# A change to a kernel

A Trainium2 kernel in raw Bass. Each change is traced through the code before it is run; then its result is given, and at the end why.

## The inputs

From the reference program:

~~~python
kernel_name = 'mk_cond_resid_d1_seqx_r2_4bcdfd'
_drawn_inputs = setup_inputs
def setup_inputs(seed: int=0):
    np.random.seed(seed)
    _w = jnp.asarray
    def _rec_inputs():
        import jax
        import jax.numpy as jnp
        _rk = jax.random.key(seed)
        x = 4.136e-05 + 0.9999 * jax.random.normal(jax.random.fold_in(_rk, 1), (32, 512, 512), jnp.float32)
        _lenS = 512 - jax.random.randint(jax.random.fold_in(_rk, 7), (32,), 0, max(1, 512 // 4) + 1, jnp.int32)
        _lenS2 = 512 - jax.random.randint(jax.random.fold_in(_rk, 8), (32,), 0, max(1, 512 // 4) + 1, jnp.int32)
        cond_1024 = -0.00608245 + 1.00131 * jax.random.normal(jax.random.fold_in(_rk, 11), (32, 512), jnp.float32)
        return (x, cond_1024)
    x, cond_1024 = _rec_inputs()
    def _L0_cond_setup():
        import jax, jax.numpy as jnp
        import numpy as np
        B, T, D_IN, V_IN, E = (64, 128, 512, 512, 512)
        key = jax.random.key(seed)
        ks = jax.random.split(key, 16)
        s = 0.01
        return {'video': jax.random.normal(ks[0], (B, V_IN), jnp.float32), 'seq': jax.random.normal(ks[1], (B, T, D_IN), jnp.float32), 'W_z': jax.random.normal(ks[2], (D_IN, E), jnp.float32) * s, 'U_z': jax.random.normal(ks[3], (E, E), jnp.float32) * s, 'C_z': jax.random.normal(ks[4], (V_IN, E), jnp.float32) * s, 'b_z': jnp.zeros((E,), jnp.float32), 'W_r': jax.random.normal(ks[5], (D_IN, E), jnp.float32) * s, 'U_r': jax.random.normal(ks[6], (E, E), jnp.float32) * s, 'C_r': jax.random.normal(ks[7], (V_IN, E), jnp.float32) * s, 'b_r': jnp.zeros((E,), jnp.float32), 'W': jax.random.normal(ks[8], (D_IN, E), jnp.float32) * s, 'U': jax.random.normal(ks[9], (E, E), jnp.float32) * s, 'C': jax.random.normal(ks[10], (V_IN, E), jnp.float32) * s, 'b': jnp.zeros((E,), jnp.float32)}
    _L0_cond_all = _L0_cond_setup()
    _L0_cond_in = {k: v for k, v in _L0_cond_all.items() if k in ('W_z', 'U_z', 'C_z', 'b_z', 'W_r', 'U_r', 'C_r', 'b_r', 'W', 'U', 'C', 'b')}
    del _L0_cond_all
    return {'x': x, 'cond_1024': cond_1024, 'L0_cond_W_z': _L0_cond_in['W_z'], 'L0_cond_U_z': _L0_cond_in['U_z'], 'L0_cond_C_z': _L0_cond_in['C_z'], 'L0_cond_b_z': _L0_cond_in['b_z'], 'L0_cond_W_r': _L0_cond_in['W_r'], 'L0_cond_U_r': _L0_cond_in['U_r'], 'L0_cond_C_r': _L0_cond_in['C_r'], 'L0_cond_b_r': _L0_cond_in['b_r'], 'L0_cond_W': _L0_cond_in['W'], 'L0_cond_U': _L0_cond_in['U'], 'L0_cond_C': _L0_cond_in['C'], 'L0_cond_b': _L0_cond_in['b']}
def setup_inputs(seed=0):
    import zlib
    import numpy as np
    out = dict(_drawn_inputs(seed))
    spreads = {'L0_cond_b_z': (0.0, 0.8), 'L0_cond_b_r': (0.0, 0.8), 'L0_cond_b': (0.0, 0.1)}
    factors = {'L0_cond_W_z': 3.823,
     'L0_cond_U_z': 8.0,
     'L0_cond_C_z': 4.656,
     'L0_cond_W_r': 8.0,
     'L0_cond_U_r': 8.0,
     'L0_cond_C_r': 8.0}
    for name, (base, spread) in spreads.items():
        noise = np.random.default_rng([zlib.crc32(name.encode()), seed]).standard_normal(out[name].shape)
        drawn = base * np.exp(spread * noise) if base else spread * noise
        out[name] = jnp.asarray(drawn.astype(out[name].dtype))
    for name, factor in factors.items():
        out[name] = (out[name] * factor).astype(out[name].dtype)
    return out
~~~

## The kernel

This version passes the check below.

~~~python
import concourse.bass as bass
from concourse import mybir
from contextlib import ExitStack
def conditioned_gru_residual_kernel(nc, x, cond, W_z, U_z, C_z, b_z, W_r, U_r, C_r, b_r, W_h, U_h, C_h, b_h, out):
    f32, f16, bf16, i32 = mybir.dt.float32, mybir.dt.float16, mybir.dt.bfloat16, mybir.dt.int32
    ALU, ACT, AX = mybir.AluOpType, mybir.ActivationFunctionType, mybir.AxisListType
    B, T, D = x.shape
    E = U_z.shape[1]
    P = 128
    J = P // B
    Q = P // B
    N = E // J
    G = 3
    R, Z, C = 0, 1, 2
    BANK = 512
    SET = 4
    BLOCK = 8
    BODY = 8
    BUFS = 4
    OUTS = 2
    STEPS = BLOCK * BODY
    PASSES = T // STEPS
    SLOTS = 4
    HALVES = 2
    PARTS = ((0, 0), (0, 1), (1, 0))
    GROUPS = Q * len(PARTS)
    BEFORE_C = 3
    POW = 14
    LEAST = 2.0 ** -60
    SETS = T // SET
    TOTAL_STEP, POWER_STEP, UP_STEP, DOWN_STEP = 0, 1, 2, 2
    SUM_STEP, WHOLE_STEP, HIGH_STEP, LOW_STEP, TURN_AHEAD = 1, 2, 3, 0, 3
    UZ = G
    SPLITS = (UZ, R, Z, C)
    assert D == E and J * N == E and Q * B == N and T % STEPS == 0
    x_rows = x.rearrange("b (n t) (j e) -> n j b t e", t=BLOCK, j=J)
    out_rows = out.rearrange("b (n t) (j e) -> n j b t e", t=BLOCK, j=J)
    ctx = ExitStack()
    with ctx:
        def sb(name, shape, dt=f32):
            return ctx.enter_context(nc.sbuf_tensor(name, shape, dt))
        def sem(name):
            return ctx.enter_context(nc.semaphore(name))
        u = sb("u", [P, G, Q, E])
        w_stage = sb("w_stage", [P, G, Q, E])
        w = [sb(n, [P, G, Q, E], f16) for n in ("w_hi", "w_lo")]
        uz = [sb(n, [P, Q, E], f16) for n in ("uz_hi", "uz_lo")]
        h_hi, h_lo = sb("h_hi", [P, N], f16), sb("h_lo", [P, N], f16)
        z_up, z_down, z_minus = sb("z_up", [P, 1]), sb("z_down", [P, 1]), sb("z_minus", [P, 1])
        c_w = sb("c_w", [P, G, Q, E])
        x_nat = [sb(f"x_nat{n}", [P, BLOCK, N]) for n in range(BUFS)]
        result = [sb(f"result{n}", [P, BLOCK, N]) for n in range(OUTS)]
        x_abs = sb("x_abs", [P, SET * N], bf16)
        x_sum = sb("x_sum", [P, 3])
        x_pow, x_up, x_down = ([sb(f"{n}{k}", [P, c]) for k in range(2)] for n, c in (("x_pow", 1), ("x_up", 1), ("x_down", G)))
        x_whole = sb("x_whole", [P, SET * N])
        x_parts = [sb(f"x_parts{k}", [P, SET * N, 2], f16) for k in range(2)]
        x_t = sb("x_t", [P, SET, N, 2], f16)
        row_sum, all_sum = sb("row_sum", [P, B]), sb("all_sum", [P, B])
        w_top, w_pow, w_up, w_down = (sb(n, [P, G + 1]) for n in ("w_top", "w_pow", "w_up", "w_down"))
        state = sb("state", [P, SLOTS, N])
        h_t = sb("h_t", [P, N])
        reset = sb("reset", [P, N])
        reset_t = sb("reset_t", [P, N])
        gate_r, gate_z, gate_c = sb("gate_r", [P, N]), sb("gate_z", [P, N]), sb("gate_c", [P, N])
        keep, kept, taken = sb("keep", [P, N]), sb("kept", [P, N]), sb("taken", [P, N])
        cond_nat = sb("cond_nat", [P, N])
        cond_t = sb("cond_t", [P, N])
        bias = sb("bias", [P, G, N])
        base = sb("base", [P, G, N])
        zeros = sb("zeros", [P, BANK], f16)
        banks = [ctx.enter_context(nc.psum_tensor(f"banks{k}", [P, G, BANK], f32)) for k in range(2)]
        p_bank = [ctx.enter_context(nc.psum_tensor(f"p_bank{k}", [P, BANK], f32)) for k in range(2)]
        def cell(k, g):
            return banks[k][:, g, 0:N]
        s_state_zero, s_zeros = sem("s_state_zero"), sem("s_zeros")
        s_cond_in, s_bias_in = sem("s_cond_in"), sem("s_bias_in")
        s_c_in, s_w_in, s_u_in = ([sem(f"{n}{g}") for g in range(G)] for n in ("s_c_in", "s_w_in", "s_u_in"))
        s_cond_t, s_base_mm, s_base, s_bits = sem("s_cond_t"), sem("s_base_mm"), sem("s_base"), sem("s_bits")
        x_in = [sem(f"x_in{n}") for n in range(BUFS)]
        result_out = [sem(f"result_out{n}") for n in range(OUTS)]
        s_row_sum, s_all_sum = sem("s_row_sum"), sem("s_all_sum")
        s_w_top, s_w_total, s_w_link, s_w_up, s_w_hi, s_w_lo = (
            sem(n) for n in ("s_w_top", "s_w_total", "s_w_link", "s_w_up", "s_w_hi", "s_w_lo"))
        h_hi_ready, h_lo_ready, s_z_scale = sem("h_hi_ready"), sem("h_lo_ready"), sem("s_z_scale")
        x_whole_ready, x_down_ready = sem("x_whole_ready"), sem("x_down_ready")
        x_summed, x_totaled, x_link, x_scaled = sem("x_summed"), sem("x_totaled"), sem("x_link"), sem("x_scaled")
        x_hi_ready, x_lo_ready, x_t_ready = sem("x_hi_ready"), sem("x_lo_ready"), sem("x_t_ready")
        seeded, projected = sem("seeded"), sem("projected")
        r_mm, z_mm, c_mm = sem("r_mm"), sem("z_mm"), sem("c_mm")
        r_gate, z_keep, z_gate, c_gate = sem("r_gate"), sem("z_keep"), sem("z_gate"), sem("c_gate")
        reset_ready, reset_t_ready = sem("reset_ready"), sem("reset_t_ready")
        kept_ready, taken_ready = sem("kept_ready"), sem("taken_ready")
        h_ready, h_t_ready, out_ready = sem("h_ready"), sem("h_t_ready"), sem("out_ready")
        def stage_of(g):
            return u[:, Z] if g == UZ else w_stage[:, g]
        def split_of(g, part_):
            return uz[part_][:] if g == UZ else w[part_][:, g]
        def half(a):
            return slice(N // HALVES * a, N // HALVES * (a + 1))
        def part(j):
            return slice(B * j, B * (j + 1))
        def cols(c):
            return slice(N * c, N * (c + 1))
        block = ctx.enter_context(nc.Block())
        @block.sync
        def _(sp):
            def load_x(n, j):
                for p in range(J):
                    sp.dma_start(x_nat[j][part(p)], x_rows[n, p]).then_inc(x_in[j], 16)
            def load_weights(tile, source, done):
                rows = source.rearrange("(j q s) e -> j s q e", j=J, q=Q)
                for p in range(J):
                    sp.dma_start(tile[part(p)], rows[p]).then_inc(done, 16)
            for p in range(J):
                sp.dma_start(cond_nat[part(p)], cond[:, cols(p)]).then_inc(s_cond_in, 16)
            for g, b in enumerate((b_r, b_z, b_h)):
                for p in range(J):
                    sp.dma_start(bias[part(p), g], b[cols(p)].unsqueeze(0).to_broadcast([B, N])).then_inc(s_bias_in, 16)
            for n in range(BUFS):
                load_x(n, n)
            for g, c in enumerate((C_r, C_z, C_h)):
                load_weights(c_w[:, g], c, s_c_in[g])
            load_weights(u[:, Z], U_z, s_u_in[Z])
            for g, m in enumerate((W_r, W_z, W_h)):
                load_weights(w_stage[:, g], m, s_w_in[g])
            load_weights(u[:, R], U_r, s_u_in[R])
            load_weights(u[:, C], U_h, s_u_in[C])
            def block_of_steps(i, j, last):
                n = i * BODY + j
                sp.wait_ge(out_ready, BLOCK * (n + 1) if last else sp.snap(BLOCK * n + BLOCK))
                if not (last and j >= BODY - BUFS):
                    load_x(n + BUFS, j % BUFS)
                for p in range(J):
                    sp.dma_start(out_rows[n, p], result[j % OUTS][part(p)]).then_inc(result_out[j % OUTS], 16)
            with nc.Fori(0, PASSES - 1, engines=[sp.engine], hint_back_edge=True) as i:
                for j in range(BODY):
                    block_of_steps(i, j, False)
            for j in range(BODY):
                block_of_steps(PASSES - 1, j, True)
            for n in range(OUTS):
                sp.wait_ge(result_out[n], 16 * J * (T // BLOCK // OUTS))
        @block.gpsimd
        def _(pool):
            nc.gpsimd.memset(state[:], 0.0).then_inc(s_state_zero, 1)
            nc.gpsimd.memset(h_t[:], 0.0).then_inc(s_state_zero, 1)
            nc.gpsimd.memset(zeros[:], 0.0).then_inc(s_zeros, 1)
            nc.gpsimd.memset(all_sum[:], 1.0).then_inc(s_all_sum, 1)
            nc.gpsimd.memset(row_sum[:], 0.0).then_inc(s_row_sum, 1)
            for p in range(J):
                pool.wait_ge(s_row_sum, p + 1)
                nc.gpsimd.affine_select(out=row_sum[:], in_=row_sum[:], compare_op=ALU.not_equal, fill=1.0, base=-B * p,
                                        pattern=[[-1, B]], channel_multiplier=1).then_inc(s_row_sum, 1)
            pool.wait_ge(s_state_zero, 2)
            pool.sem_inc(h_t_ready, HALVES)
            def rest_of_x(k, sets):
                pool.wait_ge(x_hi_ready, sets)
                nc.gpsimd.tensor_tensor(x_parts[k][:, :, 1], x_whole[:], x_parts[k][:, :, 0], ALU.subtract)\
                    .then_inc(x_lo_ready, 1)
            rest_of_x(0, 1)
            def step(i, tt, first, last):
                s = i * STEPS + tt
                j, t = divmod(tt, BLOCK)
                m = tt // SET + 1
                now = s + 1 if first or last else pool.snap(s + 1)
                pool.wait_ge(z_keep, now)
                nc.gpsimd.tensor_tensor(kept[:], keep[:], state[:, (tt - 1) % SLOTS], ALU.mult).then_inc(kept_ready, 1)
                if tt % SET == LOW_STEP and not (last and m == STEPS // SET):
                    sets = i * (STEPS // SET) + (m + 1)
                    rest_of_x(m % 2, sets if first or last else pool.snap(sets))
                o = j % OUTS
                if t == 0 and (j >= OUTS or not first):
                    pool.wait_ge(result_out[o], 16 * J * (i * (BODY // OUTS) + j // OUTS))
                pool.wait_ge(h_ready, HALVES * (s + 1) if first or last else pool.snap(HALVES * s + HALVES))
                nc.gpsimd.tensor_tensor(result[o][:, t], x_nat[j % BUFS][:, t], state[:, tt % SLOTS], ALU.add)\
                    .then_inc(out_ready, 1)
            for tt in range(STEPS):
                step(0, tt, True, False)
            with nc.Fori(1, PASSES - 1, engines=[pool.engine], hint_back_edge=True) as i:
                for tt in range(STEPS):
                    step(i, tt, False, False)
            for tt in range(STEPS):
                step(PASSES - 1, tt, False, True)
        @block.tensor
        def _(pe):
            def product(out, turned, weights, first=False, halves=None):
                for q in range(Q):
                    if halves is not None and q % (Q // HALVES) == 0:
                        pe.wait_ge(*halves[q * HALVES // Q])
                    for j in range(J):
                        last = nc.tensor.matmul(out[part(j)], turned[:, part(q)], weights[:, q, cols(j)],
                                                start=first and q == 0, stop=q == Q - 1, skip_group_check=True)
                return last
            def project(k, c, g0, g1):
                for f in range(g0, g1):
                    q, (a, b) = f // len(PARTS), PARTS[f % len(PARTS)]
                    for j in range(J):
                        last = nc.tensor.matmul(p_bank[k][part(j), 0:G * N], x_t[:, c, part(q), a],
                                                w[b][:, :, q, cols(j)], start=f == 0, stop=f == GROUPS - 1,
                                                skip_group_check=True)
                    if f == GROUPS - 1:
                        last.then_inc(projected, 1)
            def total(out, ones, of):
                for j in range(J):
                    last = nc.tensor.matmul(out[part(j)], ones[:], of, start=True, stop=True, skip_group_check=True)
                return last
            def total_x(k, c, of, sets):
                pe.wait_ge(x_summed, sets)
                total(p_bank[k][:, G * N + c:G * N + c + 1], row_sum, x_sum[:, of:of + 1]).then_inc(x_totaled, 1)
            def update_product(out, now):
                pe.wait_ge(h_hi_ready, now)
                for a, b in PARTS:
                    if a == 1:
                        pe.wait_ge(h_lo_ready, now)
                    for q in range(Q):
                        for j in range(J):
                            last = nc.tensor.matmul(out[part(j)], (h_hi, h_lo)[a][:, part(q)], uz[b][:, q, cols(j)],
                                                    start=False, stop=q == Q - 1, skip_group_check=True)
                return last
            pe.wait_ge(s_row_sum, J + 1)
            for m in range(2):
                total_x(1, m, 1 + m, m + 1)
            pe.wait_ge(s_cond_t, 1)
            for g in range(G):
                pe.wait_ge(s_c_in[g], 16 * J)
                product(cell(1, g), cond_t, c_w[:, g], first=True).then_inc(s_base_mm, 1)
            pe.wait_ge(s_zeros, 1)
            pe.wait_ge(s_base, G)
            for k in range(2):
                for g in range(G):
                    nc.tensor.matmul(banks[k][:, g], zeros[:, 0:P], zeros[:], start=True, stop=True).then_inc(s_bits, 1)
            pe.wait_ge(s_all_sum, 1)
            for m, g in enumerate(SPLITS):
                pe.wait_ge(s_w_top, m + 1)
                total(p_bank[0][:, G * N + 2 + g:G * N + 3 + g], all_sum, w_top[:, g:g + 1]).then_inc(s_w_total, 1)
                pe.wait_ge(s_w_up, m + 1)
            pe.wait_ge(s_w_hi, G + 1)
            pe.wait_ge(s_w_lo, G + 1)
            for s in range(2):
                pe.wait_ge(x_t_ready, s + 1)
                project(s, s, 0, GROUPS)
            for g in range(G):
                pe.wait_ge(s_u_in[g], 16 * J)
            def step(m, c, last):
                s = m * SET + c
                k = c % 2
                fill = not (last and s >= T - 2)
                def count(v):
                    return v if last else pe.snap(v)
                now = count(s + 1)
                halves = [count(HALVES * s + (a + 1)) for a in range(HALVES)]
                pe.wait_ge(seeded, now)
                product(cell(k, R), h_t, u[:, R], halves=[(h_t_ready, a) for a in halves]).then_inc(r_mm, 1)
                update_product(cell(k, Z), now).then_inc(z_mm, 1)
                if fill:
                    if c == TOTAL_STEP and not (last and m >= SETS - 2):
                        total_x(TOTAL_STEP % 2, 0, 0, count(m + 3))
                    pe.wait_ge(x_t_ready, count(s + 3))
                    project(k, (c + 2) % SET, 0, BEFORE_C)
                product(cell(k, C), reset_t, u[:, C], halves=[(reset_t_ready, a) for a in halves]).then_inc(c_mm, 1)
                if fill:
                    project(k, (c + 2) % SET, BEFORE_C, GROUPS)
            with pe.Fori(0, SETS - 2) as m:
                for c in range(SET):
                    step(m, c, False)
            for m in range(SETS - 2, SETS):
                for c in range(SET):
                    step(m, c, True)
        @block.scalar
        def _(act):
            def set_of(m):
                return x_nat[m // 2 % BUFS][:, m % 2 * SET:(m % 2 + 1) * SET]
            def sum_x(m, c):
                nc.scalar.activation(x_abs[:], set_of(m), ACT.Abs, accum_out=x_sum[:, c:c + 1]).then_inc(x_summed, 1)
            def whole_x(m):
                nc.scalar.activation(x_whole[:], set_of(m), ACT.Copy, scale=x_up[m % 2][:]).then_inc(x_whole_ready, 1)
            def high_x(m):
                nc.scalar.activation(x_parts[m % 2][:, :, 0], set_of(m), ACT.Copy, scale=x_up[m % 2][:])\
                    .then_inc(x_hi_ready, 1)
            act.wait_ge(x_in[0], 16 * J)
            sum_x(0, 1)
            act.wait_ge(x_summed, 1)
            sum_x(1, 2)
            act.wait_ge(x_scaled, 1)
            whole_x(0)
            high_x(0)
            act.wait_ge(x_in[1], 16 * J)
            act.wait_ge(x_summed, 2)
            sum_x(2, 0)
            act.wait_ge(x_scaled, 2)
            act.wait_ge(x_lo_ready, 1)
            whole_x(1)
            high_x(1)
            for m, g in enumerate(SPLITS):
                act.wait_ge(s_w_up, m + 1)
                nc.scalar.activation(split_of(g, 0), stage_of(g), ACT.Copy, scale=w_up[:, g:g + 1]).then_inc(s_w_hi, 1)
            act.wait_ge(s_z_scale, 1)
            def step(i, tt, last):
                s = i * STEPS + tt
                k = tt % 2
                now = s + 1 if last else act.snap(s + 1)
                act.wait_ge(h_t_ready, HALVES * (s + 1) if last else act.snap(HALVES * s + HALVES))
                nc.scalar.activation(h_hi[:], h_t[:], ACT.Copy, scale=2.0 ** POW).then_inc(h_hi_ready, 1)
                act.wait_ge(r_mm, now)
                nc.scalar.activation(gate_r[:], cell(k, R), ACT.Sigmoid).then_inc(r_gate, 1)
                act.wait_ge(z_mm, now)
                nc.scalar.activation(keep[:], cell(k, Z), ACT.Sigmoid, scale=z_minus[:]).then_inc(z_keep, 1)
                nc.scalar.activation(gate_z[:], cell(k, Z), ACT.Sigmoid, scale=z_down[:]).then_inc(z_gate, 1)
                act.wait_ge(c_mm, now)
                nc.scalar.activation(gate_c[:], cell(k, C), ACT.Tanh).then_inc(c_gate, 1)
                def count(v):
                    return v if last else act.snap(v)
                def more(sets):
                    return not (last and tt // SET + sets >= STEPS // SET)
                m, t = divmod(tt, SET)
                now_m = i * (STEPS // SET) + m
                if t == SUM_STEP and more(3):
                    act.wait_ge(x_totaled, count(now_m + 3))
                    if (m + 3) % 2 == 0:
                        b, u_ = divmod((m + 3) // 2, BUFS)
                        act.wait_ge(x_in[u_], count(16 * J * (i * (BODY // BUFS) + b + 1)))
                    sum_x(m + 3, 0)
                if t == WHOLE_STEP and more(2):
                    act.wait_ge(x_scaled, count(now_m + 3))
                    act.wait_ge(x_lo_ready, count(now_m + 2))
                    whole_x(m + 2)
                if t == HIGH_STEP and more(2):
                    act.wait_ge(x_t_ready, count(SET * (now_m + 1)))
                    high_x(m + 2)
            with nc.Fori(0, PASSES - 1, engines=[act.engine], hint_back_edge=True) as i:
                for tt in range(STEPS):
                    step(i, tt, False)
            for tt in range(STEPS):
                step(PASSES - 1, tt, True)
        @block.vector
        def _(dve):
            V = nc.vector
            links = [0]
            def link(op):
                op.then_inc(s_w_link, 1)
                links[0] += 1
                dve.wait_ge(s_w_link, links[0])
            def up_of(out, power, pow_=POW):
                return V.tensor_scalar(out.bitcast(i32), power.bitcast(i32), -1.0, float((254 + pow_) << 23),
                                       ALU.mult, ALU.add)
            def exponent_of(out, power):
                return V.tensor_scalar(out.bitcast(i32), power.bitcast(i32), 0x7F800000, None, ALU.bitwise_and)
            def power_x(k, total, m, count):
                dve.wait_ge(x_totaled, count(m + 1))
                exponent_of(x_pow[k][:], total).then_inc(x_link, 1)
            def up_x(k, m, count):
                dve.wait_ge(x_link, count(2 * m + 1))
                V.tensor_scalar(x_pow[k][:], x_pow[k][:], LEAST, None, ALU.max).then_inc(x_link, 1)
                dve.wait_ge(x_link, count(2 * m + 2))
                up_of(x_up[k][:], x_pow[k][:]).then_inc(x_scaled, 1)
            def scale_down(k):
                V.tensor_scalar(x_down[k][:], w_down[:, 0:G], x_pow[k][:], None, ALU.mult).then_inc(x_down_ready, 1)
            def turn_x(k, c, sets):
                dve.wait_ge(x_lo_ready, sets)
                V.transpose(x_t[:, c].rearrange("p n a -> p (n a)").bitcast(i32),
                            x_parts[k][:, cols(c)].rearrange("p n a -> p (n a)").bitcast(i32)).then_inc(x_t_ready, 1)
            def seed(k, d, gates):
                for g in gates:
                    last = V.scalar_tensor_tensor(cell(k, g), p_bank[k][:, cols(g)], x_down[d][:, g:g + 1], base[:, g],
                                                  ALU.mult, ALU.add)
                    if g == C:
                        last.then_inc(seeded, 1)
            def top_of_w(m):
                g = SPLITS[m]
                dve.wait_ge((s_u_in[Z] if g == UZ else s_w_in[g]), 16 * J)
                V.tensor_reduce(w_top[:, g:g + 1], stage_of(g), AX.XY, ALU.max, apply_absolute_value=True)\
                    .then_inc(s_w_top, 1)
                dve.wait_ge(s_w_total, m + 1)
                power = w_pow[:, g:g + 1]
                link(V.tensor_copy(power, p_bank[0][:, G * N + 2 + g:G * N + 3 + g]))
                link(exponent_of(power, power))
                link(V.tensor_scalar(power, power, LEAST, None, ALU.max))
                up_of(w_up[:, g:g + 1], power).then_inc(s_w_up, 1)
                link(V.tensor_scalar(w_down[:, g:g + 1], power, 2.0 ** (-2 * POW), None, ALU.mult))
            def rest_of_w(m):
                g = SPLITS[m]
                dve.wait_ge(s_w_hi, m + 1)
                flat = [t.rearrange("p q e -> p (q e)") for t in (split_of(g, 1), stage_of(g), split_of(g, 0))]
                V.scalar_tensor_tensor(flat[0], flat[1], w_up[:, g:g + 1], flat[2], ALU.mult, ALU.subtract)\
                    .then_inc(s_w_lo, 1)
            def scales_of_z():
                link(V.tensor_copy(z_down[:], w_down[:, UZ:UZ + 1]))
                link(V.tensor_scalar(z_minus[:], z_down[:], -1.0, None, ALU.mult))
                link(up_of(z_up[:], w_pow[:, UZ:UZ + 1], 2 * POW))
                link(V.tensor_scalar(base[:, Z], base[:, Z], z_up[:], None, ALU.mult))
                dve.sem_inc(s_z_scale, 1)
            dve.wait_ge(s_cond_in, 16 * J)
            V.transpose(cond_t[:], cond_nat[:]).then_inc(s_cond_t, 1)
            dve.wait_ge(x_totaled, 2)
            for m in range(2):
                power_x(m, p_bank[1][:, G * N + m:G * N + m + 1], m, int)
                up_x(m, m, int)
            for c in range(TURN_AHEAD):
                turn_x(0, c, 1)
            dve.wait_ge(s_bias_in, 16 * J * G)
            for g in range(G):
                dve.wait_ge(s_base_mm, g + 1)
                V.tensor_tensor(base[:, g], cell(1, g), bias[:, g], ALU.add).then_inc(s_base, 1)
            dve.wait_ge(s_base, G)
            top_of_w(0)
            scales_of_z()
            for m in range(1, G + 1):
                top_of_w(m)
                rest_of_w(m - 1)
            rest_of_w(G)
            link(V.tensor_scalar(w_down[:, Z:Z + 1], w_down[:, Z:Z + 1], z_up[:], None, ALU.mult))
            scale_down(0)
            dve.wait_ge(s_bits, 2 * G)
            dve.wait_ge(x_down_ready, 1)
            dve.wait_ge(projected, 1)
            seed(0, 0, range(G))
            def step(i, tt, last):
                s = i * STEPS + tt
                m, t = divmod(tt, SET)
                now_m = i * (STEPS // SET) + m
                old, new = state[:, (tt - 1) % SLOTS], state[:, tt % SLOTS]
                def count(v):
                    return v if last else dve.snap(v)
                now = count(s + 1)
                def more(sets):
                    return not (last and m + sets >= STEPS // SET)
                ahead = (tt + 1) % 2, (tt + 1) // SET % 2
                if not (last and tt == STEPS - 1):
                    if t == SET - 1:
                        dve.wait_ge(x_down_ready, count(now_m + 2))
                    dve.wait_ge(projected, count(s + 2))
                    seed(*ahead, (R,))
                dve.wait_ge(h_hi_ready, now)
                V.scalar_tensor_tensor(h_lo[:], h_t[:], 2.0 ** POW, h_hi[:], ALU.mult, ALU.subtract)\
                    .then_inc(h_lo_ready, 1)
                if t == POWER_STEP and more(2):
                    power_x(m % 2, p_bank[TOTAL_STEP % 2][:, G * N:G * N + 1], now_m + 2, count)
                if t == UP_STEP and more(2):
                    up_x(m % 2, now_m + 2, count)
                if t == DOWN_STEP and more(1):
                    scale_down((m + 1) % 2)
                dve.wait_ge(r_gate, now)
                for a in range(HALVES):
                    ready = count(HALVES * s + (a + 1))
                    V.tensor_tensor(reset[:, half(a)], gate_r[:, half(a)], old[:, half(a)], ALU.mult).then_inc(reset_ready, 1)
                    dve.wait_ge(reset_ready, ready)
                    V.transpose(reset_t[:, half(a)], reset[:, half(a)]).then_inc(reset_t_ready, 1)
                if not (last and tt == STEPS - 1):
                    seed(*ahead, (Z, C))
                dve.wait_ge(kept_ready, now)
                if not (last and tt >= STEPS - TURN_AHEAD):
                    ahead_m, c = divmod(tt + TURN_AHEAD, SET)
                    turn_x(ahead_m % 2, c, count(i * (STEPS // SET) + (ahead_m + 1)))
                dve.wait_ge(c_gate, now)
                V.tensor_tensor(taken[:], gate_c[:], gate_z[:], ALU.mult).then_inc(taken_ready, 1)
                dve.wait_ge(taken_ready, now)
                for a in range(HALVES):
                    ready = count(HALVES * s + (a + 1))
                    V.tensor_tensor(new[:, half(a)], taken[:, half(a)], kept[:, half(a)], ALU.add).then_inc(h_ready, 1)
                    dve.wait_ge(h_ready, ready)
                    V.transpose(h_t[:, half(a)], new[:, half(a)]).then_inc(h_t_ready, 1)
            with nc.Fori(0, PASSES - 1, engines=[dve.engine], hint_back_edge=True) as i:
                for tt in range(STEPS):
                    step(i, tt, False)
            for tt in range(STEPS):
                step(PASSES - 1, tt, True)
_INS = ["x", "cond_1024", "L0_cond_W_z", "L0_cond_U_z", "L0_cond_C_z", "L0_cond_b_z", "L0_cond_W_r", "L0_cond_U_r",
        "L0_cond_C_r", "L0_cond_b_r", "L0_cond_W", "L0_cond_U", "L0_cond_C", "L0_cond_b"]
def kernel(**inputs):
    import numpy as _np
    import concourse.bacc as _bacc
    from concourse import mybir as _mybir
    from concourse.bass_utils import run_bass_kernel_spmd as _run
    nc = _bacc.Bacc("TRN2", target_bir_lowering=False, num_devices=1)
    arrays, args = {}, []
    for name in _INS:
        a = _np.ascontiguousarray(inputs[name])
        arrays[f"in_{name}_dram"] = a
        args.append(nc.dram_tensor(f"in_{name}_dram", a.shape, _mybir.dt.from_np(a.dtype), kind="ExternalInput").ap())
    shape = inputs["x"].shape
    args.append(nc.dram_tensor("out_dram", shape, _mybir.dt.float32, kind="ExternalOutput").ap())
    conditioned_gru_residual_kernel(nc, *args)
    r = _run(nc, [arrays], core_ids=[0])
    return r.results[0]["out_dram"]
~~~

## The check

Each version is built for the chip and then run in the instruction-level simulator with its race detector on. The run must end, and the outputs must be finite and agree with the reference within bounds. A version can fail by a data race, a semaphore race, a deadlock, NaN or inf, wrong values, a read of memory that it has not written, or a refusal by the build. The simulator fills memory that was never written with NaN and refuses most reads of bytes that still belong to an earlier tile.

## Change 1, to the kernel above

~~~diff
--- before.py
+++ after.py
@@ -69,7 +69,8 @@
         bias = sb("bias", [P, G, N])
         base = sb("base", [P, G, N])
         zeros = sb("zeros", [P, BANK], f16)
-        banks = [ctx.enter_context(nc.psum_tensor(f"banks{k}", [P, G, BANK], f32)) for k in range(2)]
+        banks = [ctx.enter_context(nc.psum_tensor(f"banks{k}", [P, 2, BANK], f32)) for k in range(2)]
+        c_bank = ctx.enter_context(nc.psum_tensor("c_bank", [P, HALVES, BANK], f32))
         p_bank = [ctx.enter_context(nc.psum_tensor(f"p_bank{k}", [P, BANK], f32)) for k in range(2)]
         def cell(k, g):
             return banks[k][:, g, 0:N]
@@ -86,7 +87,7 @@
         x_whole_ready, x_down_ready = sem("x_whole_ready"), sem("x_down_ready")
         x_summed, x_totaled, x_link, x_scaled = sem("x_summed"), sem("x_totaled"), sem("x_link"), sem("x_scaled")
         x_hi_ready, x_lo_ready, x_t_ready = sem("x_hi_ready"), sem("x_lo_ready"), sem("x_t_ready")
-        seeded, projected = sem("seeded"), sem("projected")
+        seeded, c_seeded, projected = sem("seeded"), sem("c_seeded"), sem("projected")
         r_mm, z_mm, c_mm = sem("r_mm"), sem("z_mm"), sem("c_mm")
         r_gate, z_keep, z_gate, c_gate = sem("r_gate"), sem("z_keep"), sem("z_gate"), sem("c_gate")
         reset_ready, reset_t_ready = sem("reset_ready"), sem("reset_t_ready")
@@ -98,6 +99,10 @@
             return uz[part_][:] if g == UZ else w[part_][:, g]
         def half(a):
             return slice(N // HALVES * a, N // HALVES * (a + 1))
+        def half_cols(j, a):
+            return slice(N * j + N // HALVES * a, N * j + N // HALVES * (a + 1))
+        def in_halves(tile):
+            return tile.rearrange("p (a n) -> p a n", a=HALVES)
         def part(j):
             return slice(B * j, B * (j + 1))
         def cols(c):
@@ -191,6 +196,17 @@
                         last = nc.tensor.matmul(out[part(j)], turned[:, part(q)], weights[:, q, cols(j)],
                                                 start=first and q == 0, stop=q == Q - 1, skip_group_check=True)
                 return last
+            def candidate_product(halves):
+                for h in range(HALVES):
+                    pe.wait_ge(*halves[h])
+                    qs = range(Q // HALVES * h, Q // HALVES * (h + 1))
+                    for q, a in [(q, a) for q in qs for a in range(HALVES)] if h == 0 else [(q, a) for a in range(HALVES) for q in qs]:
+                        for j in range(J):
+                            last = nc.tensor.matmul(c_bank[part(j), a, 0:N // HALVES], reset_t[:, part(q)],
+                                                    u[:, C, q, half_cols(j, a)], start=False, stop=q == Q - 1,
+                                                    skip_group_check=True)
+                        if q == Q - 1:
+                            last.then_inc(c_mm, 1)
             def project(k, c, g0, g1):
                 for f in range(g0, g1):
                     q, (a, b) = f // len(PARTS), PARTS[f % len(PARTS)]
@@ -223,12 +239,12 @@
             pe.wait_ge(s_cond_t, 1)
             for g in range(G):
                 pe.wait_ge(s_c_in[g], 16 * J)
-                product(cell(1, g), cond_t, c_w[:, g], first=True).then_inc(s_base_mm, 1)
+                product(c_bank[:, 0, 0:N] if g == C else cell(1, g), cond_t, c_w[:, g], first=True).then_inc(s_base_mm, 1)
             pe.wait_ge(s_zeros, 1)
             pe.wait_ge(s_base, G)
-            for k in range(2):
-                for g in range(G):
-                    nc.tensor.matmul(banks[k][:, g], zeros[:, 0:P], zeros[:], start=True, stop=True).then_inc(s_bits, 1)
+            for tile in (*banks, c_bank):
+                for g in range(2):
+                    nc.tensor.matmul(tile[:, g], zeros[:, 0:P], zeros[:], start=True, stop=True).then_inc(s_bits, 1)
             pe.wait_ge(s_all_sum, 1)
             for m, g in enumerate(SPLITS):
                 pe.wait_ge(s_w_top, m + 1)
@@ -252,12 +268,13 @@
                 pe.wait_ge(seeded, now)
                 product(cell(k, R), h_t, u[:, R], halves=[(h_t_ready, a) for a in halves]).then_inc(r_mm, 1)
                 update_product(cell(k, Z), now).then_inc(z_mm, 1)
+                pe.wait_ge(c_seeded, now)
                 if fill:
                     if c == TOTAL_STEP and not (last and m >= SETS - 2):
                         total_x(TOTAL_STEP % 2, 0, 0, count(m + 3))
                     pe.wait_ge(x_t_ready, count(s + 3))
                     project(k, (c + 2) % SET, 0, BEFORE_C)
-                product(cell(k, C), reset_t, u[:, C], halves=[(reset_t_ready, a) for a in halves]).then_inc(c_mm, 1)
+                candidate_product([(reset_t_ready, a) for a in halves])
                 if fill:
                     project(k, (c + 2) % SET, BEFORE_C, GROUPS)
             with pe.Fori(0, SETS - 2) as m:
@@ -306,8 +323,9 @@
                 act.wait_ge(z_mm, now)
                 nc.scalar.activation(keep[:], cell(k, Z), ACT.Sigmoid, scale=z_minus[:]).then_inc(z_keep, 1)
                 nc.scalar.activation(gate_z[:], cell(k, Z), ACT.Sigmoid, scale=z_down[:]).then_inc(z_gate, 1)
-                act.wait_ge(c_mm, now)
-                nc.scalar.activation(gate_c[:], cell(k, C), ACT.Tanh).then_inc(c_gate, 1)
+                for a in range(HALVES):
+                    act.wait_ge(c_mm, HALVES * s + (a + 1) if last else act.snap(HALVES * s + (a + 1)))
+                    nc.scalar.activation(gate_c[:, half(a)], c_bank[:, a, 0:N // HALVES], ACT.Tanh).then_inc(c_gate, 1)
                 def count(v):
                     return v if last else act.snap(v)
                 def more(sets):
@@ -359,12 +377,14 @@
                 dve.wait_ge(x_lo_ready, sets)
                 V.transpose(x_t[:, c].rearrange("p n a -> p (n a)").bitcast(i32),
                             x_parts[k][:, cols(c)].rearrange("p n a -> p (n a)").bitcast(i32)).then_inc(x_t_ready, 1)
-            def seed(k, d, gates):
-                for g in gates:
+            def seed(k, d):
+                for g in (R, Z):
                     last = V.scalar_tensor_tensor(cell(k, g), p_bank[k][:, cols(g)], x_down[d][:, g:g + 1], base[:, g],
                                                   ALU.mult, ALU.add)
-                    if g == C:
-                        last.then_inc(seeded, 1)
+                last.then_inc(seeded, 1)
+            def seed_c(k, d):
+                V.scalar_tensor_tensor(c_bank[:, :, 0:N // HALVES], in_halves(p_bank[k][:, cols(C)]), x_down[d][:, C:C + 1],
+                                       in_halves(base[:, C]), ALU.mult, ALU.add).then_inc(c_seeded, 1)
             def top_of_w(m):
                 g = SPLITS[m]
                 dve.wait_ge((s_u_in[Z] if g == UZ else s_w_in[g]), 16 * J)
@@ -400,7 +420,7 @@
             dve.wait_ge(s_bias_in, 16 * J * G)
             for g in range(G):
                 dve.wait_ge(s_base_mm, g + 1)
-                V.tensor_tensor(base[:, g], cell(1, g), bias[:, g], ALU.add).then_inc(s_base, 1)
+                V.tensor_tensor(base[:, g], c_bank[:, 0, 0:N] if g == C else cell(1, g), bias[:, g], ALU.add).then_inc(s_base, 1)
             dve.wait_ge(s_base, G)
             top_of_w(0)
             scales_of_z()
@@ -410,10 +430,10 @@
             rest_of_w(G)
             link(V.tensor_scalar(w_down[:, Z:Z + 1], w_down[:, Z:Z + 1], z_up[:], None, ALU.mult))
             scale_down(0)
-            dve.wait_ge(s_bits, 2 * G)
+            dve.wait_ge(s_bits, 6)
             dve.wait_ge(x_down_ready, 1)
             dve.wait_ge(projected, 1)
-            seed(0, 0, range(G))
+            seed(0, 0)
             def step(i, tt, last):
                 s = i * STEPS + tt
                 m, t = divmod(tt, SET)
@@ -424,15 +444,13 @@
                 now = count(s + 1)
                 def more(sets):
                     return not (last and m + sets >= STEPS // SET)
-                ahead = (tt + 1) % 2, (tt + 1) // SET % 2
-                if not (last and tt == STEPS - 1):
-                    if t == SET - 1:
-                        dve.wait_ge(x_down_ready, count(now_m + 2))
-                    dve.wait_ge(projected, count(s + 2))
-                    seed(*ahead, (R,))
+                if not (last and tt >= STEPS - TURN_AHEAD):
+                    ahead_m, c = divmod(tt + TURN_AHEAD, SET)
+                    turn_x(ahead_m % 2, c, count(i * (STEPS // SET) + (ahead_m + 1)))
                 dve.wait_ge(h_hi_ready, now)
                 V.scalar_tensor_tensor(h_lo[:], h_t[:], 2.0 ** POW, h_hi[:], ALU.mult, ALU.subtract)\
                     .then_inc(h_lo_ready, 1)
+                seed_c(tt % 2, m % 2)
                 if t == POWER_STEP and more(2):
                     power_x(m % 2, p_bank[TOTAL_STEP % 2][:, G * N:G * N + 1], now_m + 2, count)
                 if t == UP_STEP and more(2):
@@ -446,19 +464,27 @@
                     dve.wait_ge(reset_ready, ready)
                     V.transpose(reset_t[:, half(a)], reset[:, half(a)]).then_inc(reset_t_ready, 1)
                 if not (last and tt == STEPS - 1):
-                    seed(*ahead, (Z, C))
+                    if t == SET - 1:
+                        dve.wait_ge(x_down_ready, count(now_m + 2))
+                    dve.wait_ge(projected, count(s + 2))
+                    seed((tt + 1) % 2, (tt + 1) // SET % 2)
                 dve.wait_ge(kept_ready, now)
-                if not (last and tt >= STEPS - TURN_AHEAD):
-                    ahead_m, c = divmod(tt + TURN_AHEAD, SET)
-                    turn_x(ahead_m % 2, c, count(i * (STEPS // SET) + (ahead_m + 1)))
-                dve.wait_ge(c_gate, now)
-                V.tensor_tensor(taken[:], gate_c[:], gate_z[:], ALU.mult).then_inc(taken_ready, 1)
-                dve.wait_ge(taken_ready, now)
-                for a in range(HALVES):
-                    ready = count(HALVES * s + (a + 1))
+                ready = [count(HALVES * s + (a + 1)) for a in range(HALVES)]
+                def take(a):
+                    dve.wait_ge(c_gate, ready[a])
+                    V.tensor_tensor(taken[:, half(a)], gate_c[:, half(a)], gate_z[:, half(a)], ALU.mult).then_inc(taken_ready, 1)
+                def renew(a):
+                    dve.wait_ge(taken_ready, ready[a])
                     V.tensor_tensor(new[:, half(a)], taken[:, half(a)], kept[:, half(a)], ALU.add).then_inc(h_ready, 1)
-                    dve.wait_ge(h_ready, ready)
+                def turn(a):
+                    dve.wait_ge(h_ready, ready[a])
                     V.transpose(h_t[:, half(a)], new[:, half(a)]).then_inc(h_t_ready, 1)
+                take(0)
+                renew(0)
+                take(1)
+                turn(0)
+                renew(1)
+                turn(1)
             with nc.Fori(0, PASSES - 1, engines=[dve.engine], hint_back_edge=True) as i:
                 for tt in range(STEPS):
                     step(i, tt, False)
~~~

### Trace

1. The diff, hunk by hunk.
 - `banks` goes from 3 to 2 banks each, and `c_bank` (`[P, 2, BANK]`) is added.
 - A semaphore `c_seeded` is added, with helpers `half_cols` and `in_halves`.
 - `candidate_product` replaces `product(cell(k, C), ...)`. It writes `c_bank[:, a, 0:64]` and increments `c_mm` twice per step.
 - The base product and base read of C use `c_bank[:, 0, 0:N]`. The zeroing loop covers `banks0`, `banks1` and `c_bank`.
 - The PE step waits on `c_seeded` before the first part of `project`.
 - ACT does Tanh in two halves, with two `c_gate` increments.
 - `seed` covers R and Z only, and `seed_c` does C.
 - In the DVE step, `turn_x` moves to the top and `seed_c` follows `h_lo`. The wait on `projected` moves from the top of the step to after the reset transposes. `take`, `renew` and `turn` are interleaved by halves.

2. Shapes and space. B=32, T=512, E=512 give J=Q=4, N=128, halves of 64. PSUM held 6+2=8 banks; now it holds 4+2+2=8. `cell` is called with g in {0, 1} in the loop, and with C only where the diff substitutes `c_bank`. `half_cols(j, a)` is 128j+64a, width 64. Each matmul writes one bank. `seed_c` takes one PSUM tensor (`p_bank`) and one SBUF tensor (`base`), output fp32, all shaped 128x2x64. VectorE may take one PSUM tensor input, so this is legal.

3. Written bits. `for tile in (*banks, c_bank)` with g in 0..1 gives six matmuls with `start=True` over 512 columns. All bits are set, and `s_bits` reaches 6, the value waited for. The later matmuls have `start=False` and add onto the seed. The base product in `c_bank[:, 0]` is read before `s_base` reaches 3, and the zeroing waits for that. Closed.

4. The candidate product, step 0. For h=0 it waits `reset_t_ready` 1 and runs q=0,1 for a=0,1, reading `reset_t` columns 0:64, which is half 0. For h=1 it waits for 2, runs a=0 with q=2,3, increments `c_mm` to 1, then runs a=1 and increments to 2. ACT waits 1 and 2; at s=5 it waits 11 and 12. While ACT reads `c_bank[:, 0]`, PE writes `c_bank[:, 1]`, a different bank. Matmuls complete in program order, so the counts cover all quadrants. Closed.

5. Can `seed_c` at step s collide with step s-1's Tanh on the single `c_bank`? `take(1)` waits `c_gate` 2(s-1)+2 before the step ends, and the second Tanh followed the last candidate matmul. PE waits `c_seeded` s+1 before writing. Closed.

6. Can PE overwrite `p_bank[k]` before `seed_c` reads its C columns? At step s, `total_x` and `project(k, ...)` follow `pe.wait_ge(c_seeded, now)`. The data `seed_c` reads carries count s+1, which the seed in step s-1 waited for (step 0 waited 1). `x_down[m % 2]` was waited for at t=3 of the previous set, and `scale_down` at t=2 writes the other one. Closed.

7. The earlier `turn_x`. At step s it writes slot (s+3)%4, last projected in PE step s-3, which brought `projected` to s. DVE waited for s+1 in step s-1. At t=1 it needs `x_lo_ready` now_m+2, which GpSimd issues at its t=0 step, from `x_hi_ready` made at t=3 of the previous set. No cycle. ACT's wait for `x_t_ready` 4(now_m+1) is met, since DVE step s brings it to s+4. In the last pass turns stop at tt=61, and PE stops filling at s=510. Closed.

8. Halved update. At step 0 `taken_ready` and `h_ready` reach 1 and 2. The waits are `ready[0]`=1 and `ready[1]`=2, and each read has its own completion wait. `turn(0)` overwrites `h_t` after both Tanh halves, hence after the PE reads of `h_t` and ACT's `h_hi`. GpSimd still waits `h_ready` 2s+2. Closed. PE's `c_seeded` wait depends only on `h_hi_ready` through DVE, so no deadlock there either.

9. What did the moved `projected` wait cover? At the old step top, `dve.wait_ge(projected, count(s + 2))` preceded everything, including `power_x`. At t=1, `power_x` reads `p_bank[TOTAL_STEP % 2][:, G * N:G * N + 1]`, column 384 of `p_bank[0]`. With s=1, m=0 the old wait was for 3. The initial projections give 2, and PE step 0's tail gives 3. That tail is `project(0, 2, BEFORE_C, GROUPS)`: 9 groups of 4 matmuls into `p_bank[0][part(j), 0:384]`, the same bank and all four quadrants. Now `projected >= 3` is waited for only after the reset transposes, later than `power_x`.

10. Does another wait order the read after that tail? Before `power_x` at s=1 DVE waits as follows.
 - `x_lo_ready` 2: from GpSimd, not tied to PE's tail.
 - `h_hi_ready` 2: ACT after `h_t_ready` 4, from step 0's `turn`, after `c_gate` 2, after `c_mm` 2. PE issues the tail after the matmul that raises `c_mm` to 2.
 - `x_totaled` 3: raised by `total_x` in PE step 0, before the tail and even before the first project part.
 - In step 0, `projected` 2: met by the initial projections.
 `r_gate` 2, which would imply PE passed the tail, comes after `power_x`. `seed_c(1, 0)` reads `p_bank[1]` and gives no order. Nothing orders the read with the tail.

11. Is overlap reachable? The tail is 36 matmuls of 384 columns, at least 160 ns of streaming each if run serially, or about 1.4 us if the four column tiles overlap fully. Meanwhile DVE and ACT need Tanh, two small products and sums, two transposes, `h_hi`, `h_lo` and `seed_c`, which is of the order of 1.5 to 2 us. The bytes differ (column 384 against 0:384), but the Trainium skill's PSUM page says a TensorE write and a VectorE read of one bank and quadrant collide even at disjoint columns, and that the guard must be by bank. The conflict recurs at t=1 of nearly every set (s=5, 9, ...). In the final pass `more(2)` stops it at the last two sets.

12. Remaining PSUM reads: `seed` for s+1 still waits `projected` s+2 directly before it. `up_x` and `scale_down` touch SBUF only.

13. Forecast. The values, counts and written bits agree, and no cycle was found. The one fault is `power_x` at t=1, reading `p_bank[0]` with no order against PE's projection tail into that bank, first at s=1. It should be reported as a PSUM bank conflict. The remaining doubt is whether disjoint columns are flagged if the modelled times happen not to meet.

Verdict before the run: it fails with a data race (chance of passing: 20 in 100).

### Result

The version failed with a data race.

~~~text
PsumBankConflict: PSUM bank conflict (core 0): DVE READ(p_bank0) and the earlier PE WRITE(p_bank0) both use PSUM bank 6, partitions 0-31, and nothing orders them: the earlier instruction is PE instruction #319 and engine DVE is only synchronized with PE instructions through #286.
Prior Instruction I-2235 :  PE Matmult out=[dt.float32@p_bank0_set:[[512, 32], [1, 384]]] in=[dt.float16@w_hi_set+1536:[[6144, 128], [2048, 3], [1, 128]], dt.float16@x_t_set+705:[[1024, 128], [2, 32]]] start_tensor_calc=False stop_tensor_calc=True tile_size=(128, 32) tile_position=(0, 0) 
Current Instruction I-6277 : DVE TensorScalarPtr wait:S[x_totaled]>=R[DVE_tmp_6274] out=[dt.int32@x_pow0_set:[[1, 128], [1, 1]]] in=[dt.int32@p_bank0_set+384:[[512, 128], [1, 1]], 2139095040] op0=AluOpType.bitwise_and reverse0=False op1=AluOpType.bypass reverse1=False apply_transpose=False is_tensor_scalar_addr=False is_scalar_tensor_tensor=False is_tensor_tensor_scan=False negate_second_output=False  update:S[x_link]++1
Prior Instruction Traceback:
  File
~~~

## Trying a fix

Steps 9 and 10 found it: #319 is group 11, `j=0`, of the tail `project(0, 2, BEFORE_C, GROUPS)`, whose 33rd matmul follows #286, the last candidate matmul. The reader is `power_x` (I-6277). It needs its own wait for `projected` at `s + 2`.

~~~diff
--- before.py
+++ after.py
@@ -453,4 +453,5 @@
                 seed_c(tt % 2, m % 2)
                 if t == POWER_STEP and more(2):
+                    dve.wait_ge(projected, count(s + 2))
                     power_x(m % 2, p_bank[TOTAL_STEP % 2][:, G * N:G * N + 1], now_m + 2, count)
                 if t == UP_STEP and more(2):
~~~

PE step s-1 raises `projected` to s+2 with its last tail matmul, so `power_x` follows every write of that tail. PE's next write to `p_bank[0]`, in step s+1, waits for a later `c_seeded`. The tail needs only `c_seeded` s, `x_t_ready` s+2 and reset halves of step s-1, all supplied earlier, so no cycle arises. The other moved reads keep their waits. A second fault hidden behind this one remains the main risk. Chance of passing: 88 in 100.

The patched version passed the check.

The run confirms the repair in simulation; on a chip it was not run. The patch cures the fault: it removes only the overlap of `power_x` with the tail, which the bank rule forbids. By the code, a place behind the wait for `r_gate` would also do, since PE raises `r_mm` of step s after that tail; this was not run. In the tail, #287 comes directly behind #286, and #319 is the 33rd matmul. One correction: "needs only" omits `seeded`, `h_t_ready`, `h_hi_ready`, `h_lo_ready` and `x_summed`.

## Why change 1 failed

The deciding rule is on the Trainium skill's PSUM page: accesses by two engines to one bank and quadrant need order even at disjoint columns. Before the change, the wait for `projected` at the top of the step protected `power_x`. On a chip, overlap in time would raise `PSUM_COLLISION` and mostly return wrong read data; not run.

The trace in hindsight. The forecast was right. Steps 9 and 10 decided it: the moved `projected` wait, and a list of the remaining waits that reaches no further than the last candidate matmul.

Step 8 is false where it says "PE's `c_seeded` wait depends only on `h_hi_ready` through DVE". In the same VectorE step `turn_x` now runs first and waits `dve.wait_ge(x_lo_ready, sets)`, so `seed_c` also depends on GpSimd's `x_lo_ready`. Step 7 had found no cycle there, and the patched version, which keeps that order, passes.

The result settles step 13's doubt: column 384 against 0:384 is flagged for lack of order. Step 11's durations are estimates that the message does not test.

To carry over. When a wait moves later within a step, list every PSUM access that now runs ahead of it, including small reads of spare columns, and check each by bank and quadrant against the accesses of the other engines there, reads as well as writes.
